# A change to a kernel

A Trainium2 kernel in Tile for eight cores. Each change is traced through the code before it is run; then its result is given, and at the end why.

## The kernel

This version passes the check below.

~~~python
import contextlib
import numpy as np
import ml_dtypes
from concourse import bass, mybir
F32 = mybir.dt.float32
BF16 = mybir.dt.bfloat16
ALU = mybir.AluOpType
ACT = mybir.ActivationFunctionType
GROUPS = [list(range(8))]
CORES = ("core_a", "core_b", "hbm")
EPS = 1e-5
TWO_PI = 2.0 * np.pi
MAGIC = float(1.5 * 2**23)
def input_shard_spec():
    h = (CORES, None)
    return {
        "L0_attn_x": (CORES, None, None),
        "L0_attn_log_A_real": h,
        "L0_attn_A_imag": h,
        "L0_attn_C_re": h,
        "L0_attn_C_im": h,
        "L0_attn_log_dt": (CORES,),
        "L0_attn_D": (CORES,),
    }
def _bf(a):
    return np.ascontiguousarray(a).astype(ml_dtypes.bfloat16)
def _fwd(pos):
    f = np.arange(128)[None, :].astype(np.float64)
    re = np.cos(TWO_PI * f * pos / 256)
    im = -np.sin(TWO_PI * f * pos / 256)
    im[:, 0] = np.cos(np.pi * pos[:, 0])
    return np.concatenate([re, im], axis=1)
def _c0():
    c = np.zeros((128, 84))
    c[:32, 0:32] = np.eye(32)
    c[:, 32:48] = 32.0 * np.arange(16)
    c[:, 48] = 1.0
    c[:, 49:81] = np.arange(32)
    return _bf(c)
def _cdft():
    m = np.arange(128)[:, None].astype(np.float64)
    f = m
    mt = m.T
    g1 = 2 * np.cos(TWO_PI * f * mt / 256) / 256
    g1[0] = 1.0 / 256
    g2 = -g1
    g2[0] = np.cos(np.pi * mt[0]) / 256
    g3 = -2 * np.sin(TWO_PI * f * mt / 256) / 256
    g3[0] = 0
    return _bf(np.concatenate([_fwd(m), g1, g2, g3, np.eye(128)], axis=1))
def _cph():
    b = np.arange(32)[:, None].astype(np.float64)
    c = np.zeros((64, 4, 256))
    for o in range(4):
        c[:32, o] = _fwd(128.0 + 32 * o + b)
        c[32:, o] = _fwd(32.0 * o + b)
    return _bf(c.reshape(64, 1024))
def kernel(tc, ins, outs):
    nc = tc.nc
    V, S, G, T = nc.vector, nc.scalar, nc.gpsimd, nc.tensor
    I = {k.replace("L0_attn_", "a_").replace("L0_ffn_", "f_"): v for k, v in ins.items()}
    out = outs[0]
    c0_d = nc.inline_tensor(_c0(), name="c0t")
    cd_d = nc.inline_tensor(_cdft(), name="cdft")
    cp_d = nc.inline_tensor(_cph(), name="cph")
    with (
        tc.sbuf_pool(name="sb", bufs=1) as sb,
        tc.sbuf_pool(name="wk", bufs=2) as wk,
        tc.psum_pool(name="psA", bufs=3) as psA,
        tc.psum_pool(name="psB", bufs=2) as psB,
        tc.psum_pool(name="psC", bufs=2) as psC,
        tc.psum_pool(name="psY", bufs=1) as psY,
    ):
        def pa(shape, dt=F32, name="pa"):
            return psA.tile(shape, dt, name=name, tag="A")
        def pb(shape, dt=F32, name="pb"):
            return psB.tile(shape, dt, name=name, tag="B")
        def py(shape, dt=F32, name="py"):
            return psY.tile(shape, dt, name=name, tag="Y")
        def pc(shape, dt=F32, name="pc"):
            return psC.tile(shape, dt, name=name, tag="C")
        def st(shape, dt=F32, name="t"):
            return sb.tile(shape, dt, name=name, tag=name)
        prm = [st([32, 64], BF16, f"prm{i}") for i in range(4)]
        c0 = st([128, 84], BF16, "c0")
        ldt = st([128, 16], BF16, "ldt")
        x = st([128, 4, 256], BF16, "x")
        dd = st([64, 32], BF16, "dd")
        cd = st([128, 768], BF16, "cd")
        cp = st([64, 4, 256], BF16, "cp")
        nc.gpsimd.dma_start(
            out=ldt[:], in_=I["a_log_dt"][:].rearrange("(g d) -> g d", g=2).unsqueeze(1).to_broadcast([2, 64, 16])
        )
        nc.sync.dma_start(out=prm[0][:], in_=I["a_log_A_real"][:, :])
        nc.scalar.dma_start(out=c0[:], in_=c0_d[:, :])
        nc.sync.dma_start(out=prm[1][:], in_=I["a_A_imag"][:, :])
        nc.sync.dma_start(out=prm[2][:], in_=I["a_C_re"][:, :])
        nc.sync.dma_start(out=prm[3][:], in_=I["a_C_im"][:, :])
        nc.gpsimd.dma_start(out=x[:], in_=I["a_x"][0].rearrange("(c p) h -> p c h", p=128))
        nc.sync.dma_start(out=cd[:], in_=cd_d[:, :])
        nc.sync.dma_start(out=cp[:], in_=cp_d[:, :].rearrange("p (o f) -> p o f", o=4))
        nc.sync.dma_start(out=dd[32:33, :], in_=I["a_D"][:].unsqueeze(0))
        lnw = st([128, 256], BF16, "lnw")
        lnb = st([128, 256], BF16, "lnb")
        nc.gpsimd.dma_start(out=lnw[:], in_=I["a_ln_w"][:].partition_broadcast(128))
        nc.gpsimd.dma_start(out=lnb[:], in_=I["a_ln_b"][:].partition_broadcast(128))
        bt = st([36, 128], BF16, "bt")
        nc.sync.dma_start(out=bt[0:32, :], in_=I["f_b1"][:, :].rearrange("e (j p) -> (e j) p", p=128))
        nc.sync.dma_start(out=bt[32:34, :], in_=I["f_ln_g"][:].rearrange("(k p) -> k p", p=128))
        nc.sync.dma_start(out=bt[34:36, :], in_=I["f_ln_b"][:].rearrange("(k p) -> k p", p=128))
        b2 = st([8, 256], BF16, "b2")
        nc.sync.dma_start(out=b2[:], in_=I["f_b2"][:, :])
        rw = st([128, 2, 8], BF16, "rw")
        nc.gpsimd.dma_start(out=rw[:], in_=I["f_rW"][:, :].rearrange("(k p) e -> p k e", p=128))
        rb = st([128, 8], BF16, "rb")
        nc.gpsimd.dma_start(out=rb[:], in_=I["f_rb"][:].partition_broadcast(128))
        w1 = st([128, 8, 2, 512], BF16, "w1")
        w2 = st([128, 8, 4, 256], BF16, "w2")
        for e in range(8):
            nc.sync.dma_start(out=w1[:, e], in_=I["f_W1"][e].rearrange("(k p) f -> p k f", p=128))
            nc.sync.dma_start(out=w2[:, e], in_=I["f_W2"][e].rearrange("(j p) h -> p j h", p=128))
        id32 = c0[0:32, 0:32]
        fa = cd[:, 0:256]
        g1, g2, g3, ident = (cd[:, 256 + 128 * i : 384 + 128 * i] for i in range(4))
        halfpi = st([128, 1], name="halfpi")
        V.memset(halfpi[:], TWO_PI / 4)
        mhalf = st([128, 4], name="mhalf")
        V.memset(mhalf[:], -0.5)
        dum = st([128, 4], name="dum")
        order = contextlib.ExitStack()
        ET = mybir.EngineType
        order.enter_context(tc.manual_schedule(engines={ET.DVE, ET.Activation, ET.Pool}))
        S.activation(dum[:, 0:1], halfpi[:], ACT.Exp)
        def stats(src, name, n):
            mv = st([128, n, 2], name=name + "mv")
            for i in range(n):
                s6 = wk.tile([128, 6], F32, name=name + "s6", tag="s6", bufs=8)
                V.bn_stats(s6[:], src(i))
                V.bn_aggr(mv[:, i, :], s6[:])
            return mv
        def rsq(mv, name, n, scale=1.0, eps=EPS):
            r = st([128, n], name=name + "r")
            ve = st([128, n], name=name + "ve")
            V.tensor_scalar(ve[:], mv[:, :, 1], scale, eps, ALU.mult, ALU.add)
            G.tensor_tensor(r[:], ve[:], mhalf[:, 0:n], ALU.pow)
            return r
        pT = pc([128, 4, 16], name="pT")
        pT2 = pc([128, 4, 16], name="pT2")
        for i in range(4):
            for g in range(2):
                T.matmul(
                    (pT if i < 2 else pT2)[64 * g : 64 * g + 64, i, :],
                    lhsT=prm[i][:],
                    rhs=id32[:, 16 * g : 16 * g + 16],
                    start=True,
                    stop=True,
                )
        dt = st([128, 16], name="dt")
        S.activation(dt[:], ldt[:], ACT.Exp)
        ea = st([128, 16], name="ea")
        S.activation(ea[:], pT[:, 0, :], ACT.Exp)
        u = st([128, 16], name="u")
        V.scalar_tensor_tensor(u[:], pT[:, 1, :], 1.0 / TWO_PI, dt[:], ALU.mult, ALU.mult)
        dre = st([128, 16], name="dre")
        V.scalar_tensor_tensor(dre[:], ea[:], -1.0, dt[:], ALU.mult, ALU.mult)
        idx = c0[:, 32:81].unsqueeze(1).to_broadcast([128, 16, 49])
        t = st([128, 16, 49], name="tph")
        V.tensor_tensor(t[:], u[:].unsqueeze(2).to_broadcast([128, 16, 49]), idx, ALU.mult)
        ra = st([128, 16, 49], name="ra")
        G.tensor_tensor(ra[:], dre[:].unsqueeze(2).to_broadcast([128, 16, 49]), idx, ALU.mult)
        E = st([128, 16, 49], name="E")
        S.activation(E[:], ra[:], ACT.Exp)
        S.activation(dum[:, 1:2], E[:, 0, 0:1], ACT.Sin)
        rr = st([128, 16, 49], name="rr")
        V.tensor_scalar(rr[:], t[:], MAGIC, None, ALU.add)
        f = st([128, 16, 49], name="f")
        V.scalar_tensor_tensor(f[:], rr[:], MAGIC, t[:], ALU.subtract, ALU.subtract)
        af = st([128, 16, 49], name="af")
        V.scalar_tensor_tensor(af[:], f[:], -1.0, f[:], ALU.mult, ALU.max)
        cs = st([128, 2, 16, 49], name="cs")
        S.activation(cs[:, 1], f[:], ACT.Sin, scale=-TWO_PI * (1 - 1e-6))
        S.activation(cs[:, 0], af[:], ACT.Sin, bias=halfpi[:], scale=-TWO_PI * (1 - 1e-6))
        S.activation(dum[:, 2:3], cs[:, 0, 0, 0:1], ACT.Gelu)
        c4 = st([128, 3, 16], name="c4")
        V.tensor_copy(c4[:, 0, :], pT[:, 1, :])
        V.tensor_copy(c4[:, 1:3, :], pT2[:, 2:4, :])
        aimc, cr, ci = (c4[:, i, :] for i in range(3))
        a2 = st([128, 2, 16], name="a2")
        G.tensor_tensor(a2[:, 0, :], ea[:], ea[:], ALU.mult)
        G.tensor_tensor(a2[:, 1, :], aimc, aimc, ALU.mult)
        q = st([128, 4, 16], name="q")
        G.tensor_tensor(q[:, 0, :], ci, aimc, ALU.mult)
        G.tensor_tensor(q[:, 1, :], cr, ea[:], ALU.mult)
        G.tensor_tensor(q[:, 2, :], ci, ea[:], ALU.mult)
        G.tensor_tensor(q[:, 3, :], cr, aimc, ALU.mult)
        den = st([128, 16], name="den")
        G.tensor_tensor(den[:], a2[:, 0, :], a2[:, 1, :], ALU.add)
        qq = st([128, 2, 16], name="qq")
        G.tensor_tensor(qq[:, 0, :], q[:, 0, :], q[:, 1, :], ALU.subtract)
        G.tensor_tensor(qq[:, 1, :], q[:, 2, :], q[:, 3, :], ALU.add)
        inv = st([128, 16], name="inv")
        V.reciprocal(inv[:], den[:])
        qr = st([128, 16], name="qr")
        V.scalar_tensor_tensor(qr[:], qq[:, 0, :], 2.0, inv[:], ALU.mult, ALU.mult)
        qi = st([128, 16], name="qi")
        V.scalar_tensor_tensor(qi[:], qq[:, 1, :], -2.0, inv[:], ALU.mult, ALU.mult)
        mv1 = st([128, 4, 2], name="mv1")
        def xstats(cs_):
            for c in cs_:
                s6 = wk.tile([128, 6], F32, name="s6", tag="s6", bufs=8)
                V.bn_stats(s6[:], x[:, c, :])
                V.bn_aggr(mv1[:, c, :], s6[:])
        xstats((0, 1))
        ecs = st([128, 2, 16, 17], name="ecs")
        R = st([128, 2, 16, 2, 32], BF16, "R")
        for c, eng in ((1, V), (0, G)):
            V.tensor_tensor(ecs[:, c], cs[:, c, :, 0:17], E[:, :, 0:17], ALU.mult)
            eng.tensor_tensor(R[:, c, :, 0], cs[:, c, :, 17:49], E[:, :, 17:49], ALU.mult)
            S.copy(R[:, c, :, 1], R[:, c, :, 0])
        nr = ecs[:, 0, :, 16:17].rearrange("p h o -> p (h o)")
        ni = ecs[:, 1, :, 16:17].rearrange("p h o -> p (h o)")
        al = st([128, 4, 16], name="al")
        V.tensor_tensor(al[:, 1, :], ni, qi[:], ALU.mult)
        V.tensor_tensor(al[:, 3, :], ni, qr[:], ALU.mult)
        V.scalar_tensor_tensor(al[:, 0, :], nr, 1.0, qr[:], ALU.subtract, ALU.mult)
        V.scalar_tensor_tensor(al[:, 2, :], nr, 1.0, qi[:], ALU.subtract, ALU.mult)
        ab = st([128, 2, 16], name="ab")
        V.tensor_tensor(ab[:, 0, :], al[:, 0, :], al[:, 1, :], ALU.subtract)
        V.tensor_tensor(ab[:, 1, :], al[:, 2, :], al[:, 3, :], ALU.add)
        m1 = st([128, 2, 16, 16], name="m1")
        m2 = st([128, 2, 16, 16], name="m2")
        for i, m in enumerate((m1, m2)):
            V.tensor_tensor(
                m[:], ecs[:, :, :, 0:16], ab[:, i, :].unsqueeze(1).unsqueeze(3).to_broadcast([128, 2, 16, 16]), ALU.mult
            )
        L = st([128, 2, 16, 16], BF16, "L")
        V.tensor_tensor(L[:, 0], m1[:, 0], m2[:, 1], ALU.subtract)
        V.scalar_tensor_tensor(L[:, 1], m1[:, 1], -1.0, m2[:, 0], ALU.mult, ALU.subtract)
        xstats((2, 3))
        r1 = rsq(mv1, "n1", 4)
        x1 = st([128, 4, 256], BF16, "x1")
        def xnorm(cs_):
            for c in cs_:
                V.tensor_scalar(x1[:, c, :], x[:, c, :], mv1[:, c, 0:1], r1[:, c : c + 1], ALU.subtract, ALU.mult)
        kb = st([64, 16, 32], BF16, "kb")
        G.memset(kb[0:32, 0:4, :], 0.0)
        for g in range(2):
            pk = pc([64, 16, 16], name="pk")
            rows = slice(64 * g, 64 * g + 64)
            for h in range(16):
                for c in range(2):
                    T.matmul(
                        pk[:, h, :],
                        lhsT=R[rows, c, h].rearrange("p g b -> p (g b)"),
                        rhs=L[rows, c, h, :],
                        start=(c == 0),
                        stop=(c == 1),
                    )
            hs = slice(16 * g, 16 * g + 16)
            V.tensor_copy(kb[0:32, 4:16, hs], pk[0:32, :, 0:12].rearrange("p h a -> p a h"))
            S.copy(kb[32:64, :, hs], pk[32:64].rearrange("p h a -> p a h"))
            if g == 0:
                xnorm((0, 1))
        V.scalar_tensor_tensor(kb[32:33, 0, :], dd[32:33, :], 1.0, kb[32:33, 0, :], ALU.add, ALU.add)
        pf = pc([128, 2, 128], name="pf")
        for c in range(2):
            for o in range(4):
                T.matmul(
                    pf[:, c, :],
                    lhsT=cp[:, o, c * 128 : c * 128 + 128],
                    rhs=kb[:, o : o + 13 : 4, :],
                    start=(o == 0),
                    stop=(o == 3),
                )
        xf = st([128, 3, 4, 256], BF16, "xf")
        def spectrum(half):
            hs = slice(2 * half, 2 * half + 2)
            for c in range(2):
                p = pb([128, 2, 256], name="pxf")
                T.matmul(p[:], lhsT=fa[:, c * 128 : c * 128 + 128], rhs=x1[:, hs, :], start=True, stop=True)
                S.copy(xf[:, c, hs, :], p[:])
            G.tensor_copy(xf[:, 2, hs, :], xf[:, 0, hs, :])
        spectrum(0)
        ks = st([128, 2, 128], BF16, "ks")
        V.tensor_copy(ks[:, 0], pf[:, 0])
        S.copy(ks[:, 1], pf[:, 1])
        xnorm((2, 3))
        kall = st([128, 8, 256], BF16, "kall")
        with tc.collective(replica_groups=GROUPS, shared_outs=[kall[:]], sems=1) as cc:
            (recv,) = cc.sems
            inc = cc.remote_dma_broadcast_einops(
                kall[:], ks[:].rearrange("p c n -> p (c n)"), remote_sem=recv, repeat="R p f -> S p R f"
            )
            cc.wait_inc(recv, inc, acquire=[kall[:]])
        spectrum(1)
        pbt = pa([128, 36], name="pbt")
        T.matmul(pbt[:], lhsT=bt[:], rhs=ident[0:36, 0:36], start=True, stop=True)
        cols = st([128, 36], name="cols")
        S.copy(cols[:], pbt[:])
        kv = kall[:].rearrange("p r (c d h) -> p c d r h", c=2, d=4)
        x2 = st([128, 4, 256], F32, "x2")
        acc = st([128, 4, 256], F32, "acc")
        inverse = ((g1, g2), (g3, g3))
        def conv(c0_, n):
            y = py([128, n, 256], name="y")
            last = c0_ + n - 1
            steps = []
            def products(d, w, c, pr, lo, k):
                V.tensor_tensor(
                    pr[:, c].rearrange("p n (r h) -> p n r h", r=8),
                    xf[:, w + c, lo : lo + k, :].rearrange("p n (r h) -> p n r h", r=8),
                    kv[:, c, d].unsqueeze(1).to_broadcast([128, k, 8, 32]),
                    ALU.mult,
                )
            def pair(d, w, pr, lo):
                V.tensor_tensor(
                    pr[:, :, 0].rearrange("p c (r h) -> p c r h", r=8),
                    xf[:, w : w + 2, lo, :].rearrange("p c (r h) -> p c r h", r=8),
                    kv[:, :, d],
                    ALU.mult,
                )
            def invert(d, w, c, pr, k):
                T.matmul(
                    y[:, n - k : n, :],
                    lhsT=inverse[w][c],
                    rhs=pr[:, c],
                    start=(d == 0 and w == 0 and c == 0),
                    stop=(d == last and w == 1 and c == 1),
                    skip_group_check=True,
                )
            def step(d, w, c, box):
                lo = max(c0_ - d, 0)
                k = last - d - lo + 1
                if c == 0:
                    box.append(wk.tile([128, 2, k, 256], BF16, name="pr", tag=f"pr{k}{d >= 2}", bufs=6))
                pr = box[0]
                if k == 1:
                    if c == 0:
                        pair(d, w, pr, lo)
                        invert(d, w, 0, pr, k)
                        invert(d, w, 1, pr, k)
                else:
                    products(d, w, c, pr, lo, k)
                    invert(d, w, c, pr, k)
            for d in range(last + 1):
                k = last - d - max(c0_ - d, 0) + 1
                for w in range(2):
                    box = []
                    for c in range(2 if k > 1 else 1):
                        steps.append(lambda d=d, w=w, c=c, box=box: step(d, w, c, box))
            return y, steps
        pending = []
        def fill(k):
            for _ in range(min(k, len(pending))):
                pending.pop(0)()
        def chain(c0_, n, y, nm):
            mv2 = stats(lambda i: y[:, i, :], nm + "n2", n)
            r2 = rsq(mv2, nm + "n2", n)
            tt = st([128, n, 256], F32, nm + "tt")
            for i in range(n):
                V.scalar_tensor_tensor(tt[:, i, :], y[:, i, :], mv2[:, i, 0:1], lnw[:], ALU.subtract, ALU.mult)
            for i in range(n):
                V.scalar_tensor_tensor(tt[:, i, :], tt[:, i, :], r2[:, i : i + 1], lnb[:], ALU.mult, ALU.add)
            mv3 = stats(lambda i: tt[:, i, :], nm + "n3", n)
            r3 = rsq(mv3, nm + "n3", n)
            fill(2)
            xs = st([128, n, 256], F32, nm + "xs")
            for i in range(n):
                V.scalar_tensor_tensor(xs[:, i, :], tt[:, i, :], r3[:, i : i + 1], x[:, c0_ + i, :], ALU.mult, ALU.add)
            mv4 = stats(lambda i: xs[:, i, :], nm + "n4", n)
            r4b = rsq(mv4, nm + "n4b", n, 1.0 + EPS, EPS * EPS)
            fill(2)
            z0 = st([128, n, 256], BF16, nm + "z0")
            for i in range(n):
                V.tensor_scalar(z0[:, i, :], xs[:, i, :], mv4[:, i, 0:1], r4b[:, i : i + 1], ALU.subtract, ALU.mult)
            zT = st([128, 2, n * 128], BF16, nm + "zT")
            for k in range(2):
                pz = pc([128, n * 128], BF16, name="pz")
                for i in range(n):
                    T.transpose(pz[:, i * 128 : i * 128 + 128], z0[:, i, k * 128 : k * 128 + 128], ident)
                S.activation(zT[:, k, :], pz[:], ACT.Identity, bias=cols[:, 34 + k : 35 + k], scale=cols[:, 32 + k : 33 + k])
            r4 = rsq(mv4, nm + "n4", n)
            fill(3)
            c3 = st([128, n], name=nm + "c3")
            G.tensor_tensor(c3[:], mv3[:, :, 0], r3[:], ALU.mult)
            for i in range(n):
                G.tensor_scalar(
                    acc[:, c0_ + i, :], xs[:, i, :], mv4[:, i, 0:1], r4[:, i : i + 1], ALU.subtract, ALU.mult
                )
                G.tensor_scalar(x2[:, c0_ + i, :], xs[:, i, :], c3[:, i : i + 1], None, ALU.subtract)
            return zT
        def router(c0_, n, zT, nm):
            pl = pc([128, n, 8], name="pl")
            for i in range(n):
                for k in range(2):
                    T.matmul(pl[:, i, :], lhsT=zT[:, k, i * 128 : i * 128 + 128], rhs=rw[:, k, :], start=(k == 0), stop=(k == 1))
            sp = [128, n, 8]
            lg = st(sp, name=nm + "lg")
            V.tensor_tensor(lg[:], pl[:], rb[:].unsqueeze(1).to_broadcast(sp), ALU.add)
            mx = st(sp, name=nm + "mx")
            for i in range(n):
                V.max(mx[:, i, :], lg[:, i, :])
            sh = st(sp, name=nm + "sh")
            V.tensor_tensor(sh[:], lg[:], mx[:, :, 0:1].to_broadcast(sp), ALU.subtract)
            th = st(sp, name=nm + "th")
            S.activation(th[:], sh[:], ACT.Tanh, scale=0.5)
            mk = st(sp, name=nm + "mk")
            V.tensor_tensor(mk[:], lg[:], mx[:, :, 1:2].to_broadcast(sp), ALU.is_ge)
            om = st(sp, name=nm + "om")
            V.tensor_scalar(om[:], th[:], -1.0, 1.0, ALU.mult, ALU.add)
            V.reciprocal(om[:], om[:])
            ex = st(sp, name=nm + "ex")
            V.scalar_tensor_tensor(ex[:], th[:], 1.0, om[:], ALU.add, ALU.mult)
            Z = st([128, n], name=nm + "Z")
            V.reduce_sum(Z[:], ex[:], axis=mybir.AxisListType.X)
            em = st(sp, name=nm + "em")
            V.tensor_tensor(em[:], ex[:], mk[:], ALU.mult)
            s2 = st([128, n], name=nm + "s2")
            V.reduce_sum(s2[:], em[:], axis=mybir.AxisListType.X)
            dn = st([128, n], name=nm + "dn")
            V.scalar_tensor_tensor(dn[:], Z[:], 1e-8, s2[:], ALU.mult, ALU.max)
            V.reciprocal(dn[:], dn[:])
            wt = st(sp, name=nm + "wt")
            V.tensor_tensor(wt[:], em[:], dn[:].unsqueeze(2).to_broadcast(sp), ALU.mult)
            wtb = st(sp, BF16, nm + "wtb")
            V.tensor_copy(wtb[:], wt[:])
            pw = pc([8, n * 128], BF16, name="pw")
            for i in range(n):
                T.transpose(pw[:, i * 128 : i * 128 + 128], wtb[:, i, :], ident)
            wT = st([8, n * 128], BF16, nm + "wT")
            V.tensor_copy(wT[:], pw[:])
            pq = pc([128, n, 256], name="pq")
            for i in range(n):
                T.matmul(pq[:, i, :], lhsT=wT[:, i * 128 : i * 128 + 128], rhs=b2[:], start=True, stop=True)
            hs = slice(c0_, c0_ + n)
            V.tensor_tensor(acc[:, hs, :], acc[:, hs, :], pq[:], ALU.add)
            return wt
        def expert(c0_, n, e, zT, wt):
            hid = wk.tile([128, 4, n * 128], BF16, name="hid", tag=f"hid{n}", bufs=8 if n == 1 else 4)
            for j in range(4):
                ph = pa([128, n * 128], name="ph")
                for k in range(2):
                    T.matmul(ph[:], lhsT=w1[:, e, k, j * 128 : j * 128 + 128], rhs=zT[:, k, :], start=(k == 0), stop=(k == 1))
                S.activation(hid[:, j, :], ph[:], ACT.Gelu, bias=cols[:, e * 4 + j : e * 4 + j + 1])
            po = pb([128, n, 256], name="po")
            for i in range(n):
                for j in range(4):
                    T.matmul(po[:, i, :], lhsT=hid[:, j, i * 128 : i * 128 + 128], rhs=w2[:, e, j, :], start=(j == 0), stop=(j == 3))
            for i in range(n):
                a = acc[:, c0_ + i, :]
                V.scalar_tensor_tensor(a, po[:, i, :], wt[:, i, e : e + 1], a, ALU.mult, ALU.add)
        ov = out[:, :, :].rearrange("b (c p) h -> p b c h", p=128)
        def finish(c0_, n, nm):
            mv5 = stats(lambda i: acc[:, c0_ + i, :], nm + "n5", n)
            r5 = rsq(mv5, nm + "n5", n)
            fin = st([128, n, 256], BF16, nm + "fin")
            for i in range(n):
                a = acc[:, c0_ + i, :]
                V.tensor_scalar(a, a, mv5[:, i, 0:1], None, ALU.subtract)
                V.scalar_tensor_tensor(fin[:, i, :], a, r5[:, i : i + 1], x2[:, c0_ + i, :], ALU.mult, ALU.add)
            every = st([128, 8, n * 256], BF16, nm + "every")
            with tc.collective(replica_groups=GROUPS, shared_outs=[every[:]], sems=1) as cc:
                (recv,) = cc.sems
                inc = cc.remote_dma_broadcast_einops(
                    every[:], fin[:].rearrange("p c h -> p (c h)"), remote_sem=recv, repeat="R p f -> S p R f"
                )
                cc.wait_inc(recv, inc, acquire=[every[:]])
            ev = every[:].rearrange("p b (c h) -> p b c h", c=n)
            for i in range(n):
                for b in (0, 4):
                    nc.sync.dma_start(out=ov[:, b : b + 4, c0_ + i], in_=ev[:, b : b + 4, i])
        pieces = tuple((i, 1, f"p{i}") for i in range(4))
        zts, wts = [None] * 4, [None] * 4
        y, steps = conv(0, 1)
        for f_ in steps:
            f_()
        ynext, pending = conv(1, 1)
        zts[0] = chain(0, 1, y, "p0")
        fill(99)
        order.close()
        wts[0] = router(0, 1, zts[0], "p0")
        zts[1] = chain(1, 1, ynext, "p1")
        wts[1] = router(1, 1, zts[1], "p1")
        for i in range(4):
            for e in range(8):
                expert(i, 1, e, zts[i], wts[i])
                if e == 1 and i < 2:
                    y, pending = conv(i + 2, 1)
                    fill(99)
                    zts[i + 2] = chain(i + 2, 1, y, f"p{i + 2}")
                if e == 3 and i < 2:
                    wts[i + 2] = router(i + 2, 1, zts[i + 2], f"p{i + 2}")
            finish(i, 1, f"p{i}")
~~~

## The check

Each version is built for the chip and then run in the instruction-level simulator with its race detector on. The run must end, and the outputs must be finite and agree with the reference within bounds. A version can fail by a data race, a semaphore race, a deadlock, NaN or inf, wrong values, a read of memory that it has not written, or a refusal by the build. The simulator fills memory that was never written with NaN and refuses most reads of bytes that still belong to an earlier tile. Tile gives a tile its slot at its first write; tiles of one tag take their slots in the order in which the code first writes them, while other ready work may be reordered; a deadlock over slots is found when the kernel is built. The race detector takes semaphore waits and drains, with what follows from them, as order. Queue order serves between TensorE's matmuls and transposes, except in the row-tile case below; on another engine it does not order a compute instruction's write after an earlier compute instruction's read, whatever the distance. It also counts as data races, when nothing orders them, two engines on one PSUM bank and 32-partition quadrant, reads included; two matmuls from different row tiles of one tiling mode into one bank and quadrant; and two Pool instructions in which different Q7 cores both read or both write the same 16 partitions, the cores being counted from each operand's start partition. A wait on an engine's compute instruction covers its earlier compute instructions. Most reads of SBUF or PSUM bytes last written under another tensor's name are refused, padding included.

## Change 1, to the kernel above

~~~diff
--- before.py
+++ after.py
@@ -102,8 +102,8 @@
         nc.sync.dma_start(out=dd[32:33, :], in_=I["a_D"][:].unsqueeze(0))
         lnw = st([128, 256], BF16, "lnw")
         lnb = st([128, 256], BF16, "lnb")
-        nc.gpsimd.dma_start(out=lnw[:], in_=I["a_ln_w"][:].partition_broadcast(128))
-        nc.gpsimd.dma_start(out=lnb[:], in_=I["a_ln_b"][:].partition_broadcast(128))
+        nc.sync.dma_start(out=lnw[:], in_=I["a_ln_w"][:].partition_broadcast(128))
+        nc.sync.dma_start(out=lnb[:], in_=I["a_ln_b"][:].partition_broadcast(128))
         bt = st([36, 128], BF16, "bt")
         nc.sync.dma_start(out=bt[0:32, :], in_=I["f_b1"][:, :].rearrange("e (j p) -> (e j) p", p=128))
         nc.sync.dma_start(out=bt[32:34, :], in_=I["f_ln_g"][:].rearrange("(k p) -> k p", p=128))
@@ -111,9 +111,9 @@
         b2 = st([8, 256], BF16, "b2")
         nc.sync.dma_start(out=b2[:], in_=I["f_b2"][:, :])
         rw = st([128, 2, 8], BF16, "rw")
-        nc.gpsimd.dma_start(out=rw[:], in_=I["f_rW"][:, :].rearrange("(k p) e -> p k e", p=128))
+        nc.sync.dma_start(out=rw[:], in_=I["f_rW"][:, :].rearrange("(k p) e -> p k e", p=128))
         rb = st([128, 8], BF16, "rb")
-        nc.gpsimd.dma_start(out=rb[:], in_=I["f_rb"][:].partition_broadcast(128))
+        nc.sync.dma_start(out=rb[:], in_=I["f_rb"][:].partition_broadcast(128))
         w1 = st([128, 8, 2, 512], BF16, "w1")
         w2 = st([128, 8, 4, 256], BF16, "w2")
         for e in range(8):
@@ -242,6 +242,8 @@
         def xnorm(cs_):
             for c in cs_:
                 V.tensor_scalar(x1[:, c, :], x[:, c, :], mv1[:, c, 0:1], r1[:, c : c + 1], ALU.subtract, ALU.mult)
+        dd1 = st([64, 32], BF16, "dd1")
+        G.tensor_scalar(dd1[32:33, :], dd[32:33, :], 1.0, None, ALU.add)
         kb = st([64, 16, 32], BF16, "kb")
         G.memset(kb[0:32, 0:4, :], 0.0)
         for g in range(2):
@@ -261,17 +263,25 @@
             S.copy(kb[32:64, :, hs], pk[32:64].rearrange("p h a -> p a h"))
             if g == 0:
                 xnorm((0, 1))
-        V.scalar_tensor_tensor(kb[32:33, 0, :], dd[32:33, :], 1.0, kb[32:33, 0, :], ALU.add, ALU.add)
-        pf = pc([128, 2, 128], name="pf")
+        pf = [pc([128, 128], name=f"pf{c}") for c in range(2)]
         for c in range(2):
             for o in range(4):
                 T.matmul(
-                    pf[:, c, :],
+                    pf[c][:],
                     lhsT=cp[:, o, c * 128 : c * 128 + 128],
                     rhs=kb[:, o : o + 13 : 4, :],
                     start=(o == 0),
-                    stop=(o == 3),
-                )
+                    stop=False,
+                    skip_group_check=True,
+                )
+            T.matmul(
+                pf[c][:, 0:32],
+                lhsT=cp[32:33, 0, c * 128 : c * 128 + 128],
+                rhs=dd1[32:33, :],
+                start=False,
+                stop=True,
+                skip_group_check=True,
+            )
         xf = st([128, 3, 4, 256], BF16, "xf")
         def spectrum(half):
             hs = slice(2 * half, 2 * half + 2)
@@ -282,8 +292,8 @@
             G.tensor_copy(xf[:, 2, hs, :], xf[:, 0, hs, :])
         spectrum(0)
         ks = st([128, 2, 128], BF16, "ks")
-        V.tensor_copy(ks[:, 0], pf[:, 0])
-        S.copy(ks[:, 1], pf[:, 1])
+        V.tensor_copy(ks[:, 0], pf[0][:])
+        S.copy(ks[:, 1], pf[1][:])
         xnorm((2, 3))
         kall = st([128, 8, 256], BF16, "kall")
         with tc.collective(replica_groups=GROUPS, shared_outs=[kall[:]], sems=1) as cc:
@@ -400,30 +410,33 @@
             mx = st(sp, name=nm + "mx")
             for i in range(n):
                 V.max(mx[:, i, :], lg[:, i, :])
-            sh = st(sp, name=nm + "sh")
-            V.tensor_tensor(sh[:], lg[:], mx[:, :, 0:1].to_broadcast(sp), ALU.subtract)
-            th = st(sp, name=nm + "th")
-            S.activation(th[:], sh[:], ACT.Tanh, scale=0.5)
-            mk = st(sp, name=nm + "mk")
-            V.tensor_tensor(mk[:], lg[:], mx[:, :, 1:2].to_broadcast(sp), ALU.is_ge)
-            om = st(sp, name=nm + "om")
-            V.tensor_scalar(om[:], th[:], -1.0, 1.0, ALU.mult, ALU.add)
-            V.reciprocal(om[:], om[:])
-            ex = st(sp, name=nm + "ex")
-            V.scalar_tensor_tensor(ex[:], th[:], 1.0, om[:], ALU.add, ALU.mult)
-            Z = st([128, n], name=nm + "Z")
-            V.reduce_sum(Z[:], ex[:], axis=mybir.AxisListType.X)
-            em = st(sp, name=nm + "em")
-            V.tensor_tensor(em[:], ex[:], mk[:], ALU.mult)
-            s2 = st([128, n], name=nm + "s2")
-            V.reduce_sum(s2[:], em[:], axis=mybir.AxisListType.X)
-            dn = st([128, n], name=nm + "dn")
-            V.scalar_tensor_tensor(dn[:], Z[:], 1e-8, s2[:], ALU.mult, ALU.max)
-            V.reciprocal(dn[:], dn[:])
+            nb = st([128, 1], name=nm + "nb")
+            G.tensor_scalar(nb[:], mx[:, 0, 0:1], -0.5, None, ALU.mult)
+            th = st([128, 8], name=nm + "th")
+            S.activation(th[:], lg[:, 0], ACT.Tanh, scale=0.5, bias=nb[:])
+            mk = st([128, 8], name=nm + "mk")
+            G.tensor_scalar(mk[:], lg[:, 0], mx[:, 0, 1:2], None, ALU.is_ge)
+            om = st([128, 8], name=nm + "om")
+            G.tensor_scalar(om[:], th[:], -1.0, 1.0, ALU.mult, ALU.add)
+            op = st([128, 8], name=nm + "op")
+            G.tensor_scalar(op[:], th[:], 1.0, None, ALU.add)
+            ex = st([128, 2, 8], name=nm + "ex")
+            G.tensor_tensor(ex[:, 0], op[:], om[:], ALU.divide)
+            G.tensor_tensor(ex[:, 1], ex[:, 0], mk[:], ALU.mult)
+            s4 = st([128, 2, 4], name=nm + "s4")
+            G.tensor_tensor(s4[:], ex[:, :, 0:4], ex[:, :, 4:8], ALU.add)
+            s2 = st([128, 2, 2], name=nm + "s2")
+            G.tensor_tensor(s2[:], s4[:, :, 0:2], s4[:, :, 2:4], ALU.add)
+            s1 = st([128, 2], name=nm + "s1")
+            G.tensor_tensor(s1[:], s2[:, :, 0], s2[:, :, 1], ALU.add)
+            dn = st([128, 1], name=nm + "dn")
+            G.tensor_scalar(dn[:], s1[:, 0:1], 1e-8, s1[:, 1:2], ALU.mult, ALU.max)
+            iv = st([128, 1], name=nm + "iv")
+            G.tensor_tensor(iv[:], mhalf[:, 0:1], dn[:], ALU.divide)
             wt = st(sp, name=nm + "wt")
-            V.tensor_tensor(wt[:], em[:], dn[:].unsqueeze(2).to_broadcast(sp), ALU.mult)
+            G.tensor_scalar(wt[:, 0], ex[:, 1], iv[:], -2.0, ALU.mult, ALU.mult)
             wtb = st(sp, BF16, nm + "wtb")
-            V.tensor_copy(wtb[:], wt[:])
+            G.tensor_copy(wtb[:], wt[:])
             pw = pc([8, n * 128], BF16, name="pw")
             for i in range(n):
                 T.transpose(pw[:, i * 128 : i * 128 + 128], wtb[:, i, :], ident)
~~~

### Trace

1. Hunks in order.
 (a) The `lnw` and `lnb` loads move from `nc.gpsimd` to `nc.sync`.
 (b) The `rw` and `rb` loads move likewise.
 (c) A new tile `dd1` [64, 32] BF16 is added, with row 32 written by `G.tensor_scalar`.
 (d) The `kb[32:33, 0, :]` update on Vector goes. `pf` becomes two [128, 128] PSUM tiles of tag C. The four K=64 matmuls have `stop=False`, and a K=1 matmul at partition 32 is added over columns 0:32.
 (e) The `ks` copies read `pf[0]` and `pf[1]`.
 (f) The router's softmax arithmetic moves to Pool, with new tiles `nb`, `op`, `s4`, `s1`, `iv` and new shapes for others.

2. DMA moves. HWDGE cannot cast, so is any of the four a cast? The destinations are BF16. The kept line `nc.sync.dma_start(out=b2[:], in_=I["f_b2"][:, :])` and the `w1`, `w2`, `bt` loads already use sync into BF16 tiles, so those inputs are BF16. The dtypes of `a_ln_w`, `a_ln_b`, `f_rW` and `f_rb` are not printed, but nothing printed singles them out. `partition_broadcast(128)` repeats a source, which is allowed. The destinations keep their names and are full tiles, so later readers wait on the new DMAs.

3. Does the algebra in (d) hold? The old code added `dd+1` to row 32 of `kb` at index a=0. For o=0, `kb[:, 0:13:4, :]` has a = 0, 4, 8, 12, so a=0 forms output columns 0:32, with weight `cp[32, 0, ...]`. The new matmul uses lhsT `cp[32:33, 0, c*128:c*128+128]` (1 x 128) and rhs `dd1[32:33, :]` (1 x 32), giving 128 x 32 into `pf[c][:, 0:32]`. The products are the same. Rounding `dd+1` alone to BF16 is of the same size as rounding the former sum.

4. Accumulation bits. The o=0 matmul has `start=True` over all 128 columns and all four quadrants, so the bits are cleared and set. o=1..3 add, and the K=1 matmul with `start=False` adds on columns 0:32, whose bits are set. Columns 32:128 never see a stop, but the PSUM page of the Trainium skill says `last_mm` behaves as 0x0, and `skip_group_check=True` is on every matmul of the group. The values close.

5. Slots of tag C, two banks. First writes run `pT` (0), `pT2` (1), `pk` g=0 (0), `pk` g=1 (1), `pf0` (0), `pf1` (1). `pf0` waits for the two copies out of the first `pk`, and `pf1` for the two out of the second. All four come earlier on Vector and ACT in the manual order. The later `pz` waits for the `ks` copies, which also come earlier. No cycle. The total is 3+2+2+1 = 8 banks, unchanged.

6. Row tiles. The four K=64 matmuls read rows 0..63; the K=1 matmul reads row 32, hence the 32-row tile at 32. Do these count as different row tiles of one mode in one bank and quadrant? The sizes differ, 64-row against 32-row, so by the stated wording they are not of one tiling mode, and the 64-row tile contains row 32. This is doubtful for the broader phrase "except across row tiles", but the narrower rule does not catch it. It stays a secondary risk.

7. `ks` copies: Vector reads bank 0 (`pf0`) and ACT reads bank 1 (`pf1`). Formerly both read one bank; now they are apart. PE writes `pf1` while Vector may read `pf0`, on different banks. No conflict.

8. Pool operand `dd1[32:33, :]`. Who writes `dd[32:33]`? The sync DMA does, and Tile waits on it. The matmul reads only `dd1[32:33]`, which is written. Now the Pool core rule: cores are counted from the operand's start partition. Here the start is 32, so channel 0, handled by core 0, reads and writes the group 32..47. The Pool instruction before it in the manual order is `rsq(mv1, "n1", 4)`: `G.tensor_tensor(r[:], ve[:], mhalf[:, 0:n], ALU.pow)` on [128, 4] from partition 0, where core 2 reads and writes 32..47. Core 0 and core 2 therefore both read, and both write, the same 16 partitions.

9. Does anything order the pair in step 8? `dd1`'s inputs are `dd` (a DMA issued early on sync with no Pool dependence) and an immediate, and its output is a fresh tile. It shares no tile with `r1`, `ve` or `mhalf`, so no data dependency on the pow exists. The GPSIMD page of the Trainium skill says that consecutive Pool instructions are not a barrier between Q7 cores: a core starts N+1 once its own share of N is done. Queue order does not serve, so the pair is likely unordered. The rule names both-read, which cannot be about shared bytes, so different tiles do not excuse it. The earlier `R[:, 0, :, 0]` multiply on Pool is 128 partitions from 0 as well; `r1`'s pow waits for Vector.

10. After `dd1`: `G.memset(kb[0:32, 0:4, :], 0.0)` has cores 0 and 1 on partitions 0..31, clear of 32..47. The next Pool instruction is `G.tensor_copy(xf[:, 2, ...])`, 128 partitions. It waits for `S.copy`, which follows PE; if the `pf` matmuls go first, the wait covers `dd1`. That side may be ordered; the side before is likely not. In the passing code every Pool operand starts at partition 0, so this pairing is new.

11. Router on Pool. The inputs `lg`, `mx`, `th` are in SBUF; no operand is in PSUM. n is 1 in every call, so `lg[:, 0]` is [128, 8]. `nb` = -0.5 max, so `th` = tanh(0.5(lg - max)). `om` = 1 - th lies in [1, 2] and `op` = 1 + th, so their quotient is exp. The halving sums 8 to 4 to 2 to 1 give Z and the masked sum. `dn` = max(1e-8 Z, the masked sum) > 0; `iv` = -0.5/dn, and times -2 gives the weight. The values agree. All operands are 128 partitions from 0, so each core keeps its own group. Same-engine read-after-write is on named tiles, which Tile tracks. Space grows by a few hundred bytes per partition.

12. Weighing. The values, slots and PSUM reads hold. The fault met first is the Pool instruction at start partition 32 beside the 128-partition pow, with no visible wait between them; the 32-row matmul into the 64-row group is a weaker doubt of the same class. The forecast is a data race on Pool, with some chance that a wait not visible in the lines orders the pair.

Verdict before the run: it fails with a data race (chance of passing: 35 in 100).

### Result

The version was refused by the build.

~~~text
AssertionError: tensor_tensor on nc.gpsimd: divide with in0 dt.float32, in1 dt.float32 and out dt.float32 has no Pool-engine datapath: with a floating-point out the Pool engine runs only pow, or add, subtract and mult on floating-point inputs (neuron-cc: NCC_IBIR766 "the Pool engine only supports pow/add/subtract/mult for float TensorTensor", or NCC_IXCG966 / NCC_IXCG083 when in0 is a 32- or 64-bit integer); use nc.vector.tensor_tensor
~~~

## Trying a fix

The build refuses a `tensor_tensor` on `nc.gpsimd` with `ALU.divide` and dt.float32 for in0, in1 and out: for a floating-point output Pool runs only pow, add, subtract and mult. The change moved the router's softmax to Pool and replaced `V.reciprocal` by two such divides. The first traced is `G.tensor_tensor(ex[:, 0], op[:], om[:], ALU.divide)`; the one into `iv`, `mhalf[:, 0:1]` over `dn[:]`, has the same fault. A repair has to supply 1/om and 1/dn without a divide. Both operands are positive: `om` is 1 - th with th at most 0, and `dn` is at least the masked sum. Pool's pow, which `rsq` already uses, with exponent -1 gives both and keeps the arithmetic on Pool, where Vector reciprocals would take it back.

~~~diff
--- before.py
+++ after.py
@@ -127,4 +127,6 @@
         mhalf = st([128, 4], name="mhalf")
         V.memset(mhalf[:], -0.5)
+        mone = st([128, 8], name="mone")
+        V.memset(mone[:], -1.0)
         dum = st([128, 4], name="dum")
         order = contextlib.ExitStack()
@@ -422,5 +424,7 @@
             G.tensor_scalar(op[:], th[:], 1.0, None, ALU.add)
             ex = st([128, 2, 8], name=nm + "ex")
-            G.tensor_tensor(ex[:, 0], op[:], om[:], ALU.divide)
+            rm = st([128, 8], name=nm + "rm")
+            G.tensor_tensor(rm[:], om[:], mone[:], ALU.pow)
+            G.tensor_tensor(ex[:, 0], op[:], rm[:], ALU.mult)
             G.tensor_tensor(ex[:, 1], ex[:, 0], mk[:], ALU.mult)
             s4 = st([128, 2, 4], name=nm + "s4")
@@ -433,7 +437,7 @@
             G.tensor_scalar(dn[:], s1[:, 0:1], 1e-8, s1[:, 1:2], ALU.mult, ALU.max)
             iv = st([128, 1], name=nm + "iv")
-            G.tensor_tensor(iv[:], mhalf[:, 0:1], dn[:], ALU.divide)
+            G.tensor_tensor(iv[:], dn[:], mone[:, 0:1], ALU.pow)
             wt = st(sp, name=nm + "wt")
-            G.tensor_scalar(wt[:, 0], ex[:, 1], iv[:], -2.0, ALU.mult, ALU.mult)
+            G.tensor_scalar(wt[:, 0], ex[:, 1], iv[:], None, ALU.mult)
             wtb = st(sp, BF16, nm + "wtb")
             G.tensor_copy(wtb[:], wt[:])
~~~

Both divides become pow with exponent -1 on positive float32 values, an operation the passing kernel already runs on Pool; dropping the factor -2.0 matches the new `iv`. The new tiles take 32 bytes per partition for `mone` and 32 for each of four `rm`. Hidden behind the refusal may be the `ALU.max` in Pool's `tensor_scalar` into `dn`, the `dd1` write at start partition 32 beside full-height Pool instructions, and the K=1 matmul. The `dd1` pair weighs most. Chance of passing: 62 in 100.

The patched version passed the check.

The run confirms that the build accepts the kernel once both divides are gone and that pow with exponent -1 agrees within the bounds. The message reports one divide; that the second falls under the same rule follows from its float32 operands and output; the patched version was not run on a chip. The patch cures the fault and gives up no part of the change. "Pool runs only pow, add, subtract and mult" holds for `tensor_tensor` with a floating-point output: `tensor_scalar` on Pool kept `ALU.is_ge` and `ALU.max` and passed. The two replacements were not tested apart.

## Why change 1 failed

The deciding rule is the build's, given in the message: the operations of a Pool `tensor_tensor` with a floating-point out are a short list, and divide is not on it. Before the change these lines were protected because the router took both reciprocals on Vector, while every `G.tensor_tensor` of the kernel used mult, add, subtract or pow.

On a chip. The build refuses this version, so no program exists and nothing reaches a chip.

The trace in hindsight. Step 11 visited the place and missed the fault. It tested "no operand is in PSUM", the values and the space, but did not ask whether Pool runs `ALU.divide` in a float `tensor_tensor`. The code hinted at it: divide was a new operation for that engine. The rule itself comes from the message.

Steps 8 and 9 forecast a race between `dd1` at partition 32 and the pow before it. The patched version keeps `G.tensor_scalar(dd1[32:33, :], ...)` and passed, so the checker did not report that pair; what keeps it quiet is not shown. Step 9's claim that the pair is unordered was not proved. Step 12 named that pair as the fault met first, and the verdict forecast a data race. Both are false: the build refused the divide before any run.

Step 6 left its row-tile doubt open; those matmuls also stand in the patched version, and no race was reported on them.

To carry over. When arithmetic moves to the Pool engine, check each operation against what that engine runs for the dtypes used: per the message, a floating-point `tensor_tensor` there allows only pow, add, subtract and mult, so a division needs another form.
